# A change to a kernel

A Trainium2 kernel in raw Bass. Each change is traced through the code before it is run; then its result is given, and at the end why.

## The inputs

The reference program's inputs, by name, type and shape:

~~~text
x: float32 [16, 56, 128]
ctx_1024: float32 [16, 1500, 128]
mask_BxS2_bk0: bool [16, 1500]
mask_BxS_bk0: bool [16, 56]
g_xattn: float32 [2]
g_ffn: float32 [2]
L0_xattn_Wq: float32 [128, 1024]
L0_xattn_Wkv: float32 [128, 2048]
L0_xattn_Wout: float32 [1024, 128]
L0_xattn_bout: float32 [128]
L0_ffn_input_ids: int32 [2, 64]
L0_ffn_gate_w: float32 [16, 128]
L0_ffn_gate_b: float32 [16]
L0_ffn_w13: float32 [16, 128, 128]
L0_ffn_w2: float32 [16, 128, 64]
L0_ffn_w13_s: float32 [128, 128]
L0_ffn_w2_s: float32 [128, 64]
L1_xattn_Wq: float32 [128, 128]
L1_xattn_Wk: float32 [128, 128]
L1_xattn_Wv: float32 [128, 128]
L1_xattn_gru_wih: float32 [384, 128]
L1_xattn_gru_whh: float32 [384, 128]
L1_xattn_gru_bih: float32 [384]
L1_xattn_gru_bhh: float32 [384]
L1_xattn_slot_norm_w: float32 [128]
L1_xattn_input_norm_w: float32 [128]
L1_ffn_gate_w: float32 [128, 32]
L1_ffn_gate_b: float32 [32]
L1_ffn_w1: float32 [32, 128, 512]
L1_ffn_b1: float32 [32, 512]
L1_ffn_w2: float32 [32, 512, 128]
L1_ffn_b2: float32 [32, 128]
~~~

## The kernel

This version passes the check below. Parts that the changes do not touch are left out, as marked.

~~~python
from contextlib import ExitStack
import concourse.bass as bass
from concourse import mybir
F32 = mybir.dt.float32
BF16 = mybir.dt.bfloat16
I32 = mybir.dt.int32
U32 = mybir.dt.uint32
U8 = mybir.dt.uint8
ALU = mybir.AluOpType
ACT = mybir.ActivationFunctionType
AX = mybir.AxisListType
B, S, D, M = 16, 56, 128, 1500
T = B * S
HALF = T // 2
NT = T // 128
H, DH = 16, 64
QT = 128 // H
TILES = S // QT
BT = B * TILES
KB, KN = 4, M // 4
# ... lines 21 to 26 stand in the diff
GB = 8
GROUPS = B // GB
QB = GB // 2
QS = QB * S
ITERS = 3
PHASES = 2 * ITERS
KW = 129
WIDE = 96
E1, F1, TOP1, CAP = 32, 512, 2, 68
FC = F1 // 128
SLOTS = E1 * CAP
ST = SLOTS // 128
TRASH = SLOTS
EARLY = 8
def build_program(nc, t):
    with ExitStack() as ctx:
        def sb(name, shape, dt=F32):
            return ctx.enter_context(nc.sbuf_tensor(name, shape, dt))
        def sem(name):
            return ctx.enter_context(nc.semaphore(name))
        mean_w = sb("mean_w", [128, 128])
        ones = sb("ones", [128, 128])
        ones_b = sb("ones_b", [128, 128], BF16)
        ident = sb("ident", [128, 128])
        before = sb("before", [128, 128])
# ... lines 52 to 54 left out
        eps_rms = sb("eps_rms", [128, 1])
        key_w = sb("key_w", [CP, 1])
        gates_in = sb("gates_in", [128, 4])
# ... lines 58 to 65 stand in the diff
        G = folded[:, 0:H * 128].rearrange("p (h j) -> p h j", h=H)
        MO = folded[:, H * 128:].rearrange("p (h j) -> p h j", h=H)
        MS = sb("MS", [128, 128])
        ymean = sb("ymean", [128, B])
        meanT = sb("meanT", [128, B])
        sumsq = sb("sumsq", [CP, B, CC])
        rms = sb("rms", [CP, B, CC])
        rkey = sb("rkey", [CP, B, CC])
# ... lines 74 to 77 left out
        any_k = sb("any_k", [BT, 1])
        active = sb("active", [BT, KB])
        prefix = sb("prefix", [BT, KB])
# ... lines 81 to 93 stand in the diff
        w2s = sb("w2s", [F0, 128])
        sc0 = sb("sc0", [128, NT, E0])
        bi0 = sb("bi0", [128, NT, E0])
# ... lines 97 to 127 left out
        posk = sb("posk", [128, TOP1, NT])
        gidx = sb("gidx", [128, TOP1, NT], I32)
        sidx = sb("sidx", [128, TOP1, NT], I32)
# ... lines 131 to 175 stand in the diff
        A = [carve(CC * S, "work").rearrange("p (c s) -> p c s", c=CC) for _ in range(2)]
        UnN = carve(QB * 128, "work").rearrange("p (s d) -> p s d", s=QB)
# ... lines 178 to 181 left out
        late_w = region[:, :].rearrange("p (e c) -> p e c", c=2 * F1)
        xtok = folded[:, 0:T].rearrange("p (n d) -> p n d", n=NT)
# ... lines 184 to 189 stand in the diff
        lg, pr, posx = (carve(NT * E1, "work").rearrange("p (n e) -> p n e", n=NT) for _ in range(3))
# ... lines 191 to 203 stand in the diff
        ld_early = sem("ld_early")
        ld_late = [sem(f"ld_late{n}") for n in range((E1 - EARLY) // 4)]
        st_zero = sem("st_zero")
# ... lines 207 to 211 left out
        const = sem("const")
# ... lines 213 to 218 left out
        ln_sd = sem("ln_sd")
        ln_rec = sem("ln_rec")
        ln_out = sem("ln_out")
        x_new = sem("x_new")
        fold_mm = sem("fold_mm")
        fold_ev = sem("fold_ev")
# ... lines 225 to 251 stand in the diff
        o_mm = sem("o_mm")
        l_ok = sem("l_ok")
        acc_ok = sem("acc_ok")
        rl_ok = sem("rl_ok")
        on_ok = sem("on_ok")
# ... lines 257 to 263 stand in the diff
        sc0_ok = sem("sc0_ok")
        rt0 = sem("rt0")
# ... lines 266 to 328 left out
        def half(h):
            return slice(h * HALF, (h + 1) * HALF)
        def bcast(ap, n):
            return ap.unsqueeze(len(ap.shape)).to_broadcast([*ap.shape, n])
# ... lines 333 to 348 left out
        def _(sp):
            sp.dma_start(xT[:, :], t["xT"]).then_inc(ld_x, 16)
            for r in range(TILES):
                sp.dma_start(km8[r * B:(r + 1) * B, 0:M], t["kv_mask"]).then_inc(ld_mask, 16)
            sp.dma_start(qm8[:, :], t["q_mask"]).then_inc(ld_mask, 16)
            for dst, name in ((wqT, "wqT"), (wkT, "wkT"), (wvT, "wvT"), (wo, "wo")):
                sp.dma_start(dst, t[name]).then_inc(ld_attn, 16)
            ctx_b = t["ctx"].rearrange("b (p c) d -> b p (c d)", p=CP)
# ... lines 357 to 378 stand in the diff
                        sp.wait_ge(u_mm, (g * PHASES - 2) * QB + s + 1)
                    for p0, p1 in ((0, 112), (112, CP)):
                        sp.dma_start(keys[p0:p1, s, :, 0:128],
                                     ctx_b[g * GB + s, p0:p1, :].rearrange("p (c d) -> p c d", c=CC)).then_inc(ld_keys[s], 16)
                    sp.dma_start(keysT[:, s, :], t["ctxT"][g * GB + s]).then_inc(ld_keys[s], 16)
            sp.wait_ge(u_mm, GROUPS * PHASES * QB)
            for e in range(0, E1 - EARLY, 4):
                sp.dma_start(late_w[:, e:e + 4, :], t["w12"][:, EARLY + e:EARLY + e + 4, :]).then_inc(ld_late[e // 4], 16)
# ... lines 387 to 391 left out
            sp.wait_ge(out_s, 2 * NT)
            sp.dma_start(t["out"].rearrange("(n p) d -> p n d", p=128), xtok).then_inc(st_out, 16)
            sp.wait_ge(st_out, 16)
        @block.gpsimd
        def _(gp):
            gp.memset(mean_w[:, :], 1.0 / D).then_inc(const, 1)
            gp.memset(ones[:, :], 1.0).then_inc(const, 1)
            gp.memset(ones_b[:, :], 1.0).then_inc(const, 1)
# ... lines 400 to 418 stand in the diff
                    allow_small_or_imprecise_dtypes=True).then_inc(const, 1)
            gp.iota(btidx[:, :], pattern=[[0, 1]], base=0, channel_multiplier=1,
# ... lines 421 to 435 stand in the diff
                     (gates_in[:, 2:4], t["g_ffn"].to_broadcast([128, 2])),
                     (bout[:, :], t["bout"]), (gw0[:, :], t["gw0"]), (gb0[:, :], t["gb0"].to_broadcast([128, E0])),
                     (ws[:, :], t["ws"]), (w2s[:, :], t["w2s"]), (wq1[:, :], t["wq1"]), (wk1[:, :], t["wk1"]),
                     (wv1[:, :], t["wv1"]), (wih[:, :], t["wih"]), (whh[:, :], t["whh"]), (bih[:, :], t["bih"]),
                     (bhh[:, :], t["bhh"]), (wslot[:, :], t["wslot"]), (wkey[:, :], t["wkey"]), (gw1[:, :], t["gw1"]),
                     (gb1[:, :], t["gb1"].to_broadcast([128, E1])), (b1T[:, :, :], t["b1T"]), (b2T[:, :], t["b2T"])]
# ... lines 442 to 452 stand in the diff
                for s in range(GB):
                    if g:
                        gp.wait_ge(u_mm, (g * PHASES - 2) * QB + s + 1)
                    gp.tensor_copy(keys[:, s, :, 128:KW], rms[:, g * GB + s, :].unsqueeze(2)).then_inc(key_col, 1)
            def slot_squares(u, k):
# ... lines 458 to 463 stand in the diff
                    slot_squares(u + 1, 1 - w % 2)
                if w == PHASES - 1 and g + 1 < GROUPS:
# ... lines 466 to 479 left out
        def _(act):
            def ln(k):
                for h in range(2):
                    act.wait_ge(ln_cent, 2 * k + h + 1)
                    act.activation(sq[:, half(h)], cen[:, half(h)], ACT.Square).then_inc(ln_sq, 1)
                for h in range(2):
                    act.wait_ge(ln_var, 2 * k + h + 1)
                    act.activation(rstd[:, half(h)], ps[:, 2 + h, 0:HALF], ACT.Sqrt, bias=eps_ln[:, :]).then_inc(ln_sd, 1)
            act.wait_ge(const, CONSTS)
            ln(0)
            for f in range(2):
                for q in range(4):
# ... lines 492 to 523 stand in the diff
            for j in range(2 * (PAIRS + 1)):
                p = 128 if j // 2 < PAIRS else F0
# ... lines 526 to 528 left out
                act.activation(sg[j % 2][:p, :], ps[:p, 2 * (j % 2), 0:HALF], ACT.Silu).then_inc(e0_act, 1)
# ... lines 530 to 533 left out
            def exponentials(g, k, u, s):
# ... lines 535 to 538 left out
                for c in range(CC):
                    i = act.activation(A[a][:CP, c, :], ps[:CP, 2 + 2 * a + c // (CC // 2), c % (CC // 2) * S:(c % (CC // 2) + 1) * S],
                                       ACT.Exp, bias=nb[:, a, c:c + 1], scale=rkey[:, g * GB + k * QB + s, c:c + 1],
                                       accum_out=sm[:, a, c:c + 1])
# ... lines 543 to 570 left out
            for c in range(4):
                act.wait_ge(tok_mm, c + 1)
                j0, j1 = ((0, 4), (4, NT))[c % 2]
                dst = (xtok, rtok)[c // 2][:, j0:j1, :].rearrange("p n d -> p (n d)")
# ... lines 575 to 589 left out
        def _(v):
            def ln(k):
# ... lines 592 to 597 left out
                for h in range(2):
                    v.wait_ge(ln_rec, 2 * k + h + 1)
                    v.tensor_tensor(xln[:, half(h)], cen[:, half(h)], rstd[:, half(h)], ALU.mult).then_inc(ln_out, 1)
            def chain(signal):
                count = [0]
                def step(ins, wait=True):
                    count[0] += 1
# ... lines 605 to 614 stand in the diff
            step(v.tensor_reduce(act_q[:, :], keepq[:, :], AX.X, ALU.max))
            step(v.tensor_reduce(act_k[:, :], km8[:BT, 0:M].rearrange("p (k m) -> p k m", k=KB), AX.X, ALU.max))
# ... lines 617 to 620 left out
            for b in range(1, KB):
                step(v.tensor_tensor(prefix[:, b:b + 1], prefix[:, b - 1:b], active[:, b - 1:b], ALU.add))
# ... lines 623 to 628 stand in the diff
                step(v.tensor_scalar(lists_w[:, b, 1:2], btidx[:, :], float(KB), float(b), ALU.mult, ALU.add), wait=False)
# ... lines 630 to 636 stand in the diff
                v.tensor_scalar(hot_r[b][:BT, :], iota_r[:BT, :], rank[:, b:b + 1], active[:, b:b + 1],
                                ALU.is_equal, ALU.mult).then_inc(plan_hot, 1)
            v.tensor_tensor(keep_d[:BT, :].rearrange("p (b t q) -> p t b q", t=TILES, q=QT),
# ... lines 640 to 712 stand in the diff
            v.wait_ge(sc0_ok, 1)
            step(v.tensor_tensor(bi0[:, :, :], sc0[:, :, :], over_tiles(gb0[:, :]), ALU.add))
            for j in range(NT):
                step(v.max(top8[:, j, :], bi0[:, j, :]), wait=j == NT - 1)
            for j in range(NT):
                step(v.max_index(idx8[:, j, :], top8[:, j, :], bi0[:, j, :]), wait=j == NT - 1)
# ... lines 719 to 915 left out
        def _(pe):
# ... lines 917 to 928 left out
            for f, (left, right) in enumerate(((wqT, wkT), (wvT, wo))):
                for q in range(4):
                    if f:
                        pe.wait_ge(fold_ev, q + 1)
                    r0 = DH * (q % 2)
                    for m in range(4):
                        pair = 4 * (q // 2) + m
# ... lines 936 to 1004 stand in the diff
            for j in range(NT):
                mm = pe.matmul(ps[:, 4, j * E0:(j + 1) * E0], xln[:, j * 128:(j + 1) * 128], gw0[:, :], start=True, stop=True)
            mm.then_inc(lg0_mm, 1)
            pe.wait_ge(comb_ok, 1)
            for j in range(NT):
                c = j * 128
                for c0, c1 in ((c, min(c + 128, max(c, HALF))), (max(c, min(HALF, c + 128)), c + 128)):
                    if c1 > c0:
                        mm = pe.transpose(ps[:E0, 4 + c0 // HALF, c0 % HALF:c0 % HALF + c1 - c0],
# ... lines 1014 to 1019 stand in the diff
                if j >= 2:
                    pe.wait_ge(e0_up, j - 1)
# ... lines 1022 to 1030 left out
            def down(j):
# ... lines 1032 to 1037 left out
                pe.matmul(ps[:, 4 + h, 0:HALF], w, x, start=(pair == 0), stop=(pair == PAIRS),
                          skip_group_check=True).then_inc(e0_y, 1)
            last = 2 * (PAIRS + 1)
# ... lines 1041 to 1176 left out
            for c in range(5):
                if c >= 2:
                    pe.wait_ge(yt_ev, c - 1)
                for j in range(4 * c, min(4 * c + 4, ST)):
# ... lines 1181 to 1188 stand in the diff
    from concourse import mybir as _mybir
    from concourse.bass_utils import run_bass_kernel_spmd as _run
# ... lines 1191 to 1195 left out
    w13 = a["L0_ffn_w13"]
# ... lines 1197 to 1245 left out
~~~

## The check

Each version is built for the chip and then run in the instruction-level simulator with its race detector on. The run must end, and the outputs must be finite and agree with the reference within bounds. A version can fail by a data race, a semaphore race, a deadlock, NaN or inf, wrong values, a read of memory that it has not written, or a refusal by the build. The simulator fills memory that was never written with NaN and refuses most reads of bytes that still belong to an earlier tile. The race detector takes semaphore waits and drains, with what follows from them, as order. Queue order serves between TensorE's matmuls and transposes, except in the row-tile case below; on another engine it does not order a compute instruction's write after an earlier compute instruction's read, whatever the distance. It also counts as data races, when nothing orders them, two engines on one PSUM bank and 32-partition quadrant, reads included; two matmuls from different row tiles of one tiling mode into one bank and quadrant; and two Pool instructions in which different Q7 cores both read or both write the same 16 partitions, the cores being counted from each operand's start partition. A wait on an engine's compute instruction covers its earlier compute instructions. Most reads of SBUF or PSUM bytes last written under another tensor's name are refused, padding included.

## Change 1, to the kernel above

~~~diff
--- before.py
+++ after.py
@@ -21,6 +21,9 @@
 KP, KC = 125, 3
 ITEMS = BT * KB
 BIG = 1e30
+NOTHING = BT
+UNUSED = BT + 1
+KEY_BUFS = 4
 E0, F0, TOP0, ROUTE = 16, 64, 4, 2.5
 PAIRS = E0 // 2
 CP, CC = 125, 12
@@ -58,8 +61,7 @@
         gates = sb("gates", [128, 4])
         bout = sb("bout", [128, 1])
         xT = sb("xT", [128, T])
-        xln_p = sb("xln_p", [128, T + QT])
-        xln = xln_p[:, 0:T]
+        xln = sb("xln", [128, T])
         ln_tiles = sb("ln_tiles", [128, 3 * T])
         cen, sq, rstd = (ln_tiles[:, k * T:(k + 1) * T] for k in range(3))
         folded = sb("folded", [128, 2 * H * 128])
@@ -81,13 +83,22 @@
         rowsum = sb("rowsum", [BT, 1])
         rank = sb("rank", [BT, KB])
         firstc = sb("firstc", [BT, KB])
+        lastc = sb("lastc", [BT, KB])
         bstep = sb("bstep", [BT, TILES - 1])
         bidx = sb("bidx", [BT, 1])
         btidx = sb("btidx", [BT, 1])
-        lists_w = sb("lists_w", [BT, KB, 2], BF16)
+        lists_w = sb("lists_w", [BT, KB, 3], BF16)
         first_w = sb("first_w", [BT, KB, 128], BF16)
         item_n = sb("item_n", [1, 1], I32)
-        stat = sb("stat", [128, 8])
+        m_run = sb("m_run", [128, 1])
+        l_run = sb("l_run", [128, 1])
+        l_inv = sb("l_inv", [128, 1])
+        m_before = sb("m_before", [128, 2])
+        m_block = sb("m_block", [128, 2])
+        m_minus = sb("m_minus", [128, 2])
+        rescale = sb("rescale", [128, 2])
+        l_block = sb("l_block", [128, 2])
+        gate_bout = sb("gate_bout", [128, 1])
         gw0 = sb("gw0", [128, E0])
         gb0 = sb("gb0", [128, E0])
         ws = sb("ws", [128, 2 * F0])
@@ -131,45 +142,49 @@
         wk = sb("wk", [128, TOP1, NT])
         trash = sb("trash", [128, TOP1, NT])
         hT = [sb(f"hT{k}", [128, FC, CAP]) for k in range(2)]
-        hx = [sb(f"hx{k}", [128, FC, CAP]) for k in range(2)]
+        hx1 = sb("hx1", [128, FC, CAP])
         early_w = sb("early_w", [128, EARLY, 2 * F1])
         region = sb("region", [128, 24 * 2 * F1])
         work = sb("work", [128, 4 * CC * S + 7 * HALF])
-        used = {"region": 0, "work": 0}
+        used = {"region": 0, "work": 0, "early": 0}
+        early = early_w[:, :, :].rearrange("p e c -> p (e c)")
         def carve(n, where="region"):
-            tile = {"region": region, "work": work}[where]
+            tile = {"region": region, "work": work, "early": early}[where]
             used[where] += n
             assert used[where] <= tile.shape[1]
             return tile[:, used[where] - n:used[where]]
+        tilesT = carve(H * (T + 2 * QT)).rearrange("p (h s) -> p h s", h=H)
         wqT, wkT, wvT, wo = (carve(H // 2 * 128).rearrange("p (h i) -> p h i", i=128) for _ in range(4))
-        mctx = [carve(CC * 128) for _ in range(2)]
-        msq = [carve(CC * 128) for _ in range(2)]
-        ictx = [carve(KC * 128).rearrange("p (c d) -> p c d", c=KC) for _ in range(2)]
-        ictxT = [carve(KN) for _ in range(2)]
-        hot_r = [carve(ITEMS // 2).bitcast(BF16) for _ in range(KB)]
-        iota_r = carve(ITEMS)
-        keep_d = carve(BT * QT)
-        imask = [carve(96).bitcast(U8) for _ in range(2)]
-        km8 = carve(376).bitcast(U8)
+        msq2 = carve(2 * CC * 128)
+        msq = [msq2[:, k * CC * 128:(k + 1) * CC * 128] for k in range(2)]
+        zero = msq2[:, 0:SLOTS]
+        padd = [carve(CC // 2 * 128), carve(CC // 2 * 128, "work")]
         item_bt = carve(ITEMS + 2).bitcast(I32)
         item_blk = carve(ITEMS + 2).bitcast(I32)
-        w13 = carve(2 * E0 * F0).rearrange("p (g n) -> p g n", g=2)
-        w2p = carve(PAIRS * 128).rearrange("p (e d) -> p e d", e=PAIRS)
-        pair_sel = carve(PAIRS * 128).rearrange("p (e d) -> p e d", e=PAIRS)
-        combT = carve(T)
-        sg = [carve(HALF) for _ in range(2)]
-        hh = [carve(HALF) for _ in range(2)]
+        item_dst = carve(ITEMS + 2).bitcast(I32)
+        mctx = [carve(CC * 128, "early") for _ in range(KEY_BUFS)]
+        hot_r = [carve(ITEMS // 2, "early").bitcast(BF16) for _ in range(KB)]
+        iota_r = carve(ITEMS, "early")
+        km8 = carve(376, "early").bitcast(U8)
+        keep_d = carve(BT * QT, "work")
+        not_first = carve(ITEMS + 1, "work")
+        first_neg = carve(ITEMS + 1, "work")
+        mask_row = [carve(96, "work").bitcast(U8) for _ in range(2)]
+        mask_b = [carve(188, "work").bitcast(BF16) for _ in range(2)]
         Qk = [carve(128, "work") for _ in range(2)]
-        maskb = [carve(KN, "work") for _ in range(2)]
-        Sm = carve(KN, "work")
         P = carve(KN, "work")
         PT = carve(KC * 128, "work").rearrange("p (c r) -> p c r", c=KC)
         acc = carve(128, "work")
         On = carve(128, "work")
-        OT = carve(128, "work")
-        ybuf = carve((BT + 1) * QT, "work")
-        not_first = carve(ITEMS, "work")
-        first_neg = carve(ITEMS, "work")
+        ictx = [carve(KC * 128, w).rearrange("p (c d) -> p c d", c=KC) for w in ("region", "work")]
+        ictxT = [carve(KN, "work") for _ in range(2)]
+        used["early"] = 0
+        w13 = carve(2 * E0 * F0, "early").rearrange("p (g n) -> p g n", g=2)
+        w2p = carve(PAIRS * 128, "early").rearrange("p (e d) -> p e d", e=PAIRS)
+        pair_sel = carve(PAIRS * 128, "early").rearrange("p (e d) -> p e d", e=PAIRS)
+        combT = carve(T, "early")
+        sg = [carve(HALF, "early") for _ in range(2)]
+        hh = [carve(HALF, "early") for _ in range(2)]
         keys = region[:CP, 0:GB * CC * KW].rearrange("p (s c d) -> p s c d", s=GB, d=KW)
         keysT = region[:, GB * CC * KW:GB * CC * KW + GB * M].rearrange("p (s m) -> p s m", s=GB)
         used["work"] = 0
@@ -184,6 +199,7 @@
         rtok = folded[:, T:2 * T].rearrange("p (n d) -> p n d", n=NT)
         ysr = folded[:, 2 * T:2 * T + SLOTS].rearrange("p (n d) -> p n d", n=ST)
         xeT = ln_tiles[:, 0:SLOTS]
+        hx = [ln_tiles[:, SLOTS:SLOTS + FC * CAP].rearrange("p (c n) -> p c n", c=FC), hx1]
         used["work"] = 0
         xe = carve(SLOTS, "work").rearrange("p (n d) -> p n d", n=ST)
         ysT = carve(SLOTS, "work")
@@ -191,13 +207,13 @@
         oh = [carve(NT * E1, "work").rearrange("p (n e) -> p n e", n=NT) for _ in range(TOP1)]
         ohb = carve(NT * E1 // 2, "work").bitcast(BF16).rearrange("p (n e) -> p n e", n=NT)
         yg = early_w[:, 0:2, 0:T]
-        zero = early_w[:, 0:3, :].rearrange("p e c -> p (e c)")[:, 0:SLOTS]
         ps = ctx.enter_context(nc.psum_tensor("ps", [128, 8, 512], F32))
         ld_x = sem("ld_x")
         ld_attn = sem("ld_attn")
         ld_small = sem("ld_small")
         ld_mask = sem("ld_mask")
-        ld_mctx = [sem(f"ld_mctx{k}") for k in range(2)]
+        ld_mctx = [sem(f"ld_mctx{k}") for k in range(KEY_BUFS)]
+        ld_itemT = [sem(f"ld_itemT{k}") for k in range(2)]
         ld_item = [sem(f"ld_item{k}") for k in range(2)]
         ld_ffn0 = sem("ld_ffn0")
         ld_keys = [sem(f"ld_keys{s}") for s in range(GB)]
@@ -225,27 +241,27 @@
         fold_sum = sem("fold_sum")
         key_sq = sem("key_sq")
         key_ss = sem("key_ss")
+        key_add = sem("key_add")
         key_sum = sem("key_sum")
         mean_ev = sem("mean_ev")
         ymean_mm = sem("ymean_mm")
         ymean_ev = sem("ymean_ev")
         rk_sd = sem("rk_sd")
         rk_ok = sem("rk_ok")
+        qa_mm = sem("qa_mm")
+        qa_ev = sem("qa_ev")
         plan = sem("plan")
         plan_rs = sem("plan_rs")
         plan_rank = sem("plan_rank")
         plan_hot = sem("plan_hot")
         plan_list = sem("plan_list")
         items_ok = sem("items_ok")
-        qk_mm = sem("qk_mm")
-        qk_ev = sem("qk_ev")
+        q_tile = sem("q_tile")
         s_mm = sem("s_mm")
-        mask_ok = sem("mask_ok")
         s_max = sem("s_max")
         m_prev = sem("m_prev")
         m_new = sem("m_new")
         m_neg = sem("m_neg")
-        alpha_ok = sem("alpha_ok")
         p_exp = sem("p_exp")
         pt_mm = sem("pt_mm")
         pt_ev = sem("pt_ev")
@@ -257,7 +273,8 @@
         ot_mm = sem("ot_mm")
         ot_ev = sem("ot_ev")
         y_mm = sem("y_mm")
-        y_ok = sem("y_ok")
+        pair_ok = sem("pair_ok")
+        y_keep = sem("y_keep")
         keep_mm = sem("keep_mm")
         res0 = sem("res0")
         lg0_mm = sem("lg0_mm")
@@ -357,22 +374,27 @@
             def load_batch(dst, b, done):
                 for p0, p1 in ((0, 112), (112, CP)):
                     sp.dma_start(dst[p0:p1, :], ctx_b[bass.ds(b, 1), p0:p1, :].rearrange("a p c -> (a p) c")).then_inc(done, 16)
-            for k in range(2):
+            for k in range(KEY_BUFS):
                 load_batch(mctx[k], k, ld_mctx[k])
-            with sp.Fori(1, B // 2) as i:
-                for k in range(2):
-                    sp.wait_ge(mean_ev, i * 2 + k - 1)
-                    load_batch(mctx[k], i * 2 + k, ld_mctx[k])
+            with sp.Fori(1, B // KEY_BUFS) as i:
+                for k in range(KEY_BUFS):
+                    sp.wait_ge(key_sq, i * KEY_BUFS + (k - KEY_BUFS + 1))
+                    sp.wait_ge(key_add, i * KEY_BUFS + (k - KEY_BUFS + 1))
+                    load_batch(mctx[k], i * KEY_BUFS + k, ld_mctx[k])
             sp.wait_ge(items_ok, 1)
             n = sp.value_load(item_n[0:1, 0:1], min_val=1, max_val=ITEMS)
+            def load_item(j, k):
+                blk = sp.value_load(item_blk[0:1, bass.ds(j, 1)], min_val=0, max_val=B * KB - 1)
+                sp.wait_ge(s_mm, j + 1)
+                sp.dma_start(ictxT[k], t["ctxT_blk"][bass.ds(blk, 1), :, :].rearrange("a p c -> (a p) c")).then_inc(ld_itemT[k], 16)
+                sp.dma_start(mask_row[k][0:1, 0:KN], t["kv_blk"][bass.ds(blk, 1), :]).then_inc(ld_itemT[k], 16)
+                sp.wait_ge(o_mm, j + 1)
+                sp.dma_start(ictx[k][:KP, :, :], t["ctx_blk"][bass.ds(blk, 1), :, :].rearrange("a (p c) d -> (a p) c d", c=KC)).then_inc(ld_item[k], 16)
             with sp.Fori(0, (n + 1) // 2) as i:
                 for k in range(2):
-                    sp.wait_ge(y_ok, i * 2 + k + 1)
-                    blk = sp.value_load(item_blk[0:1, bass.ds(i * 2 + k, 1)], min_val=0, max_val=B * KB - 1)
-                    sp.dma_start(ictx[k][:KP, :, :], t["ctx_blk"][bass.ds(blk, 1), :, :].rearrange("a (p c) d -> (a p) c d", c=KC)).then_inc(ld_item[k], 16)
-                    sp.dma_start(ictxT[k], t["ctxT_blk"][bass.ds(blk, 1), :, :].rearrange("a p c -> (a p) c")).then_inc(ld_item[k], 16)
-                    sp.dma_start(imask[k][:, 0:KN], t["kv_blk"][bass.ds(blk, 1), :].to_broadcast([128, KN])).then_inc(ld_item[k], 16)
-            sp.wait_ge(x_new, 4)
+                    load_item(sp.snap(i * 2 + k), k)
+            load_item(sp.snap((n + 1) // 2 * 2), 0)
+            sp.wait_ge(y_mm, 2)
             for g in range(GROUPS):
                 for s in range(GB):
                     if g:
@@ -400,19 +422,14 @@
             gp.memset(eps_ln[:, :], 1e-5).then_inc(const, 1)
             gp.memset(eps_rms[:, :], 1e-6).then_inc(const, 1)
             gp.memset(key_w[:, :], 1.0 / M).then_inc(const, 1)
-            gp.memset(pair_sel, 0.0).then_inc(const, 1)
             gp.memset(ident[:, :], 0.0).then_inc(const, 1)
-            gp.wait_ge(const, 8)
+            gp.wait_ge(const, 7)
             gp.affine_select(out=ident[:, :], in_=ident[:, :], compare_op=ALU.not_equal, fill=1.0, base=0,
                              pattern=[[-1, 128]], channel_multiplier=1).then_inc(const, 1)
             gp.affine_select(out=before[:, :], in_=ones[:, :], compare_op=ALU.is_gt, fill=0.0, base=0,
                              pattern=[[1, 128]], channel_multiplier=-1).then_inc(const, 1)
             gp.affine_select(out=bstep[:, :], in_=ones[:BT, 0:TILES - 1], compare_op=ALU.is_ge, fill=0.0,
                              base=-B, pattern=[[-B, TILES - 1]], channel_multiplier=1).then_inc(const, 1)
-            gp.affine_select(out=pair_sel[:E0].rearrange("p e (a i) -> p e a i", a=2),
-                             in_=pair_sel[:E0].rearrange("p e (a i) -> p e a i", a=2),
-                             compare_op=ALU.not_equal, fill=1.0, base=0,
-                             pattern=[[-2, PAIRS], [-1, 2], [0, F0]], channel_multiplier=1).then_inc(const, 1)
             gp.iota(iota_e[:, :], pattern=[[1, E1]], base=0, channel_multiplier=0,
                     allow_small_or_imprecise_dtypes=True).then_inc(const, 1)
             gp.iota(iota_r, pattern=[[1, ITEMS]], base=0, channel_multiplier=0,
@@ -421,15 +438,19 @@
                     allow_small_or_imprecise_dtypes=True).then_inc(const, 1)
             gp.iota(trash[:, :, :], pattern=[[NT * 128, TOP1], [128, NT]], base=TRASH, channel_multiplier=1,
                     allow_small_or_imprecise_dtypes=True).then_inc(const, 1)
-            gp.memset(item_bt[0:1, :], BT).then_inc(const, 1)
+            gp.memset(item_bt[0:1, :], NOTHING).then_inc(const, 1)
             gp.memset(item_blk[0:1, :], 0).then_inc(const, 1)
-            gp.wait_ge(const, 18)
+            gp.memset(item_dst[0:1, :], UNUSED).then_inc(const, 1)
+            gp.memset(not_first, 0.0).then_inc(const, 1)
+            gp.memset(first_neg, 0.0).then_inc(const, 1)
+            gp.memset(acc, 0.0).then_inc(const, 1)
+            gp.memset(On, 0.0).then_inc(const, 1)
+            gp.memset(m_run[:, :], 0.0).then_inc(const, 1)
+            gp.memset(l_run[:, :], 0.0).then_inc(const, 1)
+            gp.memset(zero, 0.0).then_inc(const, 1)
+            gp.memset(tilesT[:, :, T:T + 2 * QT], 0.0).then_inc(const, 1)
+            gp.wait_ge(const, CONSTS - 1)
             gp.tensor_copy(before_b[:, :], before[:, :]).then_inc(const, 1)
-            gp.memset(ybuf, 0.0).then_inc(const, 1)
-            gp.memset(acc, 0.0).then_inc(const, 1)
-            gp.memset(stat[:, :], 0.0).then_inc(const, 1)
-            gp.memset(zero, 0.0).then_inc(const, 1)
-            gp.memset(xln_p[:, T:T + QT], 0.0).then_inc(const, 1)
             gp.wait_ge(const, CONSTS)
             gp.dma_start(xe_dram[0:SLOTS, :].rearrange("(p n) d -> p (n d)", p=128), zero).then_inc(st_zero, 16)
             small = [(gates_in[:, 0:2], t["g_xattn"].to_broadcast([128, 2])),
@@ -442,11 +463,36 @@
             assert len(small) == SMALL
             for dst, src in small:
                 gp.dma_start(dst, src).then_inc(ld_small, 16)
+            with gp.Fori(0, B // KEY_BUFS) as i:
+                for k in range(KEY_BUFS):
+                    gp.wait_ge(ld_mctx[k], i * 32 + 32)
+                    gp.wait_ge(key_sum, i * KEY_BUFS + (k + 1))
+                    gp.tensor_tensor(padd[k % 2][:CP, :], mctx[k][:CP, 0:CC // 2 * 128], mctx[k][:CP, CC // 2 * 128:], ALU.add).then_inc(key_add, 1)
+            gp.wait_ge(key_sq, B)
+            gp.wait_ge(key_add, B)
+            gp.wait_ge(plan_list, 1)
             gp.dma_start(w13, t["w13"]).then_inc(ld_ffn0, 16)
             gp.dma_start(w2p, t["w2p"]).then_inc(ld_ffn0, 16)
-            gp.wait_ge(st_zero, 16)
-            gp.dma_start(early_w[:, :, :], t["w12"][:, 0:EARLY, :]).then_inc(ld_early, 16)
-            gp.wait_ge(x_new, 4)
+            gp.memset(pair_sel, 0.0).then_inc(pair_ok, 1)
+            gp.wait_ge(pair_ok, 1)
+            gp.affine_select(out=pair_sel[:E0].rearrange("p e (a i) -> p e a i", a=2),
+                             in_=pair_sel[:E0].rearrange("p e (a i) -> p e a i", a=2),
+                             compare_op=ALU.not_equal, fill=1.0, base=0,
+                             pattern=[[-2, PAIRS], [-1, 2], [0, F0]], channel_multiplier=1).then_inc(pair_ok, 1)
+            gp.wait_ge(items_ok, 1)
+            gp.wait_ge(qa_ev, 2 * H)
+            n = gp.value_load(item_n[0:1, 0:1], min_val=1, max_val=ITEMS)
+            def item_queries(j, k, loads):
+                bt = gp.value_load(item_bt[0:1, bass.ds(j, 1)], min_val=0, max_val=BT)
+                gp.wait_ge(ld_itemT[k], loads)
+                gp.wait_ge(s_mm, j + 1)
+                gp.tensor_scalar(mask_b[k][0:1, 0:KN], mask_row[k][0:1, 0:KN], -1.0, BIG, ALU.add, ALU.mult)
+                gp.tensor_copy(Qk[k].rearrange("p (h q) -> p h q", h=H), tilesT[:, :, bass.ds(bt * QT, QT)]).then_inc(q_tile, 1)
+            item_queries(0, 0, 32)
+            with gp.Fori(0, (n + 1) // 2) as i:
+                item_queries(gp.snap(i * 2 + 1), 1, i * 32 + 32)
+                item_queries(gp.snap(i * 2 + 2), 0, i * 32 + 64)
+            gp.wait_ge(y_mm, 2)
             gp.memset(qT_all, 0.0).then_inc(q_pad, 1)
             gp.wait_ge(rk_sd, 1)
             def key_rms(g):
@@ -458,6 +504,8 @@
                 gp.wait_ge(sl_ok, u + 1)
                 gp.tensor_tensor(sq1, slots_x[:, k, :], slots_x[:, k, :], ALU.mult).then_inc(q_sq, 1)
             key_rms(0)
+            gp.wait_ge(x_new, 4)
+            gp.dma_start(early_w[:, :, :], t["w12"][:, 0:EARLY, :]).then_inc(ld_early, 16)
             slot_squares(0, 0)
             def phase(g, w, u):
                 if prepares(g, w):
@@ -492,32 +540,41 @@
                     act.wait_ge(fold_mm, 4 * f + q + 1)
                     dst = (G, MO)[f].rearrange("p (m a) j -> p a m j", a=2)[:, q % 2, 4 * (q // 2):4 * (q // 2) + 4, :]
                     act.activation(dst, ps[:, 4 + q, :].rearrange("p (m j) -> p m j", m=4), ACT.Copy, scale=(DH ** -0.5 if f == 0 else 1.0)).then_inc(fold_ev, 1)
-            def square(k, loaded):
-                act.wait_ge(ld_mctx[k], loaded)
-                act.activation(msq[k][:CP, :], mctx[k][:CP, :], ACT.Square).then_inc(key_sq, 1)
-            for k in range(2):
-                square(k, 32)
-            with act.Fori(1, B // 2) as i:
-                for k in range(2):
-                    act.wait_ge(key_ss, i * 2 + k - 1)
-                    square(k, i * 32 + 32)
-            act.wait_ge(key_ss, B)
+            act.wait_ge(st_zero, 16)
+            with act.Fori(0, B // KEY_BUFS) as i:
+                for k in range(KEY_BUFS):
+                    b = act.snap(i * KEY_BUFS + k)
+                    for h in range(2):
+                        act.wait_ge(qa_mm, b * 2 + (h + 1))
+                        act.copy(tilesT[:, bass.ds(b, 1), half(h)], ps[:, h, 0:HALF].unsqueeze(1)).then_inc(qa_ev, 1)
+                    act.wait_ge(ld_mctx[k], i * 32 + 32)
+                    act.wait_ge(key_ss, b + 1)
+                    act.activation(msq[k % 2][:CP, :], mctx[k][:CP, :], ACT.Square).then_inc(key_sq, 1)
+            act.wait_ge(key_ss, B + 2)
             act.activation(rms[:, :, :], sumsq[:, :, :], ACT.Sqrt, bias=eps_rms[:CP, :], scale=1.0 / D).then_inc(rk_sd, 1)
             act.wait_ge(ld_small, 16 * SMALL)
             act.activation(gates[:, :], gates_in[:, :], ACT.Tanh).then_inc(gates_ok, 1)
+            def probabilities(j, k):
+                act.wait_ge(m_neg, j + 1)
+                act.activation(rescale[:, k:k + 1], m_before[:, k:k + 1], ACT.Exp, bias=m_minus[:, k:k + 1])
+                act.activation(P, ps[:, k, 0:KN], ACT.Exp, bias=m_minus[:, k:k + 1],
+                               accum_out=l_block[:, k:k + 1]).then_inc(p_exp, 1)
+            def keep_result(j):
+                dst = act.value_load(item_dst[0:1, bass.ds(j, 1)], min_val=0, max_val=UNUSED)
+                act.wait_ge(ot_mm, j + 1)
+                act.copy(tilesT[:, :, bass.ds(dst * QT, QT)], ps[:, 4, 0:128].rearrange("p (h q) -> p h q", h=H)).then_inc(ot_ev, 1)
             act.wait_ge(items_ok, 1)
             n = act.value_load(item_n[0:1, 0:1], min_val=1, max_val=ITEMS)
+            probabilities(0, 0)
             with act.Fori(0, (n + 1) // 2) as i:
                 for k in range(2):
-                    act.wait_ge(qk_mm, i * 2 + k + 1)
-                    act.copy(Qk[k], ps[:, 0, 0:128]).then_inc(qk_ev, 1)
-                    act.wait_ge(m_neg, i * 2 + k + 1)
-                    act.activation(stat[:, 4:5], stat[:, 3:4], ACT.Exp, bias=stat[:, 2:3]).then_inc(alpha_ok, 1)
-                    act.activation(P, Sm, ACT.Exp, bias=stat[:, 2:3], accum_out=stat[:, 5:6]).then_inc(p_exp, 1)
-                    act.wait_ge(pt_mm, i * 2 + k + 1)
+                    j = act.snap(i * 2 + k)
+                    act.wait_ge(pt_mm, j + 1)
+                    act.wait_ge(o_mm, j + 2)
                     act.copy(PT[:KP].rearrange("p c r -> p (c r)"), ps[:KP, 2, 0:KC * 128]).then_inc(pt_ev, 1)
-                    act.wait_ge(ot_mm, i * 2 + k + 1)
-                    act.copy(OT, ps[:, 4, 0:128]).then_inc(ot_ev, 1)
+                    probabilities(j + 1, 1 - k)
+                    keep_result(j)
+            keep_result(act.snap((n + 1) // 2 * 2))
             ln(1)
             act.wait_ge(lg0_mm, 1)
             act.activation(sc0[:, :, :].rearrange("p n e -> p (n e)"), ps[:, 4, 0:NT * E0], ACT.Sigmoid).then_inc(sc0_ok, 1)
@@ -605,10 +662,17 @@
                     ins.then_inc(signal, 1)
                     if wait:
                         v.wait_ge(signal, count[0])
+                step.count = count
                 return step
             v.wait_ge(const, CONSTS)
             v.wait_ge(ld_x, 16)
             ln(0)
+            v.sem_inc(key_ss, 2)
+            v.sem_inc(key_sum, 2)
+            v.sem_inc(s_mm, 2)
+            v.sem_inc(o_mm, 2)
+            v.sem_inc(on_ok, 1)
+            v.sem_inc(ot_ev, 1)
             step = chain(plan)
             v.wait_ge(ld_mask, 16 * (TILES + 1))
             step(v.tensor_copy(keepq[:, :], qm8[:, :]))
@@ -623,6 +687,10 @@
             v.tensor_reduce(rowsum[:, :], active[:, :], AX.X, ALU.add).then_inc(plan_rs, 1)
             step(v.tensor_scalar(firstc[:, :], prefix[:, :], 0.0, None, ALU.is_equal))
             step(v.tensor_tensor(firstc[:, :], firstc[:, :], active[:, :], ALU.mult))
+            step(v.tensor_tensor(lastc[:, :], prefix[:, :], active[:, :], ALU.add))
+            v.wait_ge(plan_rs, 1)
+            step(v.tensor_scalar(lastc[:, :], lastc[:, :], rowsum[:, 0:1], None, ALU.is_equal))
+            step(v.tensor_tensor(lastc[:, :], lastc[:, :], active[:, :], ALU.mult))
             step(v.tensor_reduce(bidx[:, :], bstep[:, :], AX.X, ALU.add))
             step(v.scalar_tensor_tensor(btidx[:, :], bidx[:, :], -float(B), btidx[:, :], ALU.mult, ALU.add))
             for b in range(KB):
@@ -630,7 +698,9 @@
                 step(v.tensor_copy(first_w[:, b, :], firstc[:, b:b + 1].to_broadcast([BT, 128])), wait=False)
             step(v.scalar_tensor_tensor(btidx[:, :], btidx[:, :], float(TILES), bidx[:, :], ALU.mult, ALU.add))
             for b in range(KB):
-                step(v.tensor_scalar(lists_w[:, b, 0:1], btidx[:, :], float(-BT), None, ALU.add))
+                step(v.tensor_scalar(lists_w[:, b, 0:1], btidx[:, :], -float(NOTHING), None, ALU.add), wait=False)
+                step(v.tensor_scalar(lists_w[:, b, 2:3], btidx[:, :], -float(UNUSED), lastc[:, b:b + 1], ALU.add, ALU.mult))
+            assert step.count[0] == PLAN_LISTS
             v.wait_ge(plan_rank, 2)
             step(v.tensor_scalar(rank[:, :], prefix[:, :], ps[:BT, 2, 0:1], None, ALU.add))
             for b in range(KB):
@@ -640,73 +710,70 @@
                             bcast(ident[:BT, 0:BT].rearrange("p (t b) -> p t b", t=TILES), QT),
                             keepq[:, :].unsqueeze(1).unsqueeze(1).to_broadcast([BT, TILES, B, QT]), ALU.mult).then_inc(plan_hot, 1)
             v.wait_ge(plan_list, 1)
-            step(v.tensor_scalar(item_bt[0:1, 0:ITEMS], ps[0:1, 4, 0:ITEMS], float(BT), None, ALU.add))
+            step(v.tensor_scalar(item_bt[0:1, 0:ITEMS], ps[0:1, 4, 0:ITEMS], float(NOTHING), None, ALU.add))
+            step(v.tensor_scalar(item_dst[0:1, 1:ITEMS + 1], ps[0:1, 2, 8:8 + ITEMS], float(UNUSED), None, ALU.add))
             step(v.tensor_copy(item_blk[0:1, 0:ITEMS], ps[0:1, 5, 0:ITEMS]))
-            step(v.tensor_scalar(not_first, ps[:, 6, 0:ITEMS], -1.0, 1.0, ALU.mult, ALU.add))
-            step(v.tensor_scalar(first_neg, ps[:, 6, 0:ITEMS], -BIG, None, ALU.mult))
+            step(v.tensor_scalar(not_first[:, 0:ITEMS], ps[:, 6, 0:ITEMS], -1.0, 1.0, ALU.mult, ALU.add))
+            step(v.tensor_scalar(first_neg[:, 0:ITEMS], ps[:, 6, 0:ITEMS], -BIG, None, ALU.mult))
             v.tensor_scalar(item_n[:, :], ps[0:1, 2, 1:2], 1.0, None, ALU.max).then_inc(items_ok, 1)
-            def key_sums(k, b):
-                v.wait_ge(key_sq, b + 1)
-                v.tensor_reduce(sumsq[:, bass.ds(b, 1), :], msq[k][:CP, :].rearrange("p (a c d) -> p a c d", a=1, d=D),
-                                AX.X, ALU.add).then_inc(key_ss, 1)
-                v.wait_ge(key_sum, b + 1)
-                v.tensor_copy(meanT[:, bass.ds(b, 1)], ps[:, (3, 1)[k], 0:1]).then_inc(mean_ev, 1)
+            v.wait_ge(fold_ev, 8)
+            v.tensor_reduce(MS[:, :], MO.rearrange("p h j -> p j h"), AX.X, ALU.add).then_inc(fold_sum, 1)
             with v.Fori(0, B // 2) as i:
                 for k in range(2):
-                    key_sums(k, v.snap(i * 2 + k))
-            v.wait_ge(rk_sd, 1)
-            v.reciprocal(rkey[:, :, :], rms[:, :, :]).then_inc(rk_ok, 1)
-            v.wait_ge(fold_ev, 8)
-            v.tensor_reduce(MS[:, :], MO.rearrange("p h j -> p j h"), AX.X, ALU.add).then_inc(fold_sum, 1)
-            v.wait_ge(ymean_mm, 1)
-            v.tensor_copy(ymean[:, :], ps[:, 7, 0:B]).then_inc(ymean_ev, 1)
+                    b = v.snap(i * 2 + k)
+                    v.wait_ge(key_sq, b + 1)
+                    v.tensor_reduce(sumsq[:, bass.ds(b, 1), :], msq[k][:CP, :].rearrange("p (a c d) -> p a c d", a=1, d=D),
+                                    AX.X, ALU.add).then_inc(key_ss, 1)
+            v.wait_ge(key_sum, B + 2)
+            v.tensor_copy(meanT[:, :], ps[:, 3, 0:B]).then_inc(mean_ev, 1)
+            def block_maximum(j, k):
+                v.wait_ge(s_mm, j + 3)
+                v.scalar_tensor_tensor(m_before[:, k:k + 1], m_run[:, :], not_first[:, bass.ds(j, 1)],
+                                       first_neg[:, bass.ds(j, 1)], ALU.mult, ALU.add).then_inc(m_prev, 1)
+                v.tensor_reduce(m_block[:, k:k + 1], ps[:, k, 0:KN], AX.X, ALU.max).then_inc(s_max, 1)
+                v.wait_ge(m_prev, j + 1)
+                v.wait_ge(s_max, j + 1)
+                v.tensor_tensor(m_run[:, :], m_block[:, k:k + 1], m_before[:, k:k + 1], ALU.max).then_inc(m_new, 1)
+                v.wait_ge(m_new, j + 1)
+                v.tensor_scalar(m_minus[:, k:k + 1], m_run[:, :], -1.0, None, ALU.mult).then_inc(m_neg, 1)
+            def accumulate(j, k):
+                v.wait_ge(p_exp, j + 1)
+                v.scalar_tensor_tensor(l_run[:, :], l_run[:, :], rescale[:, k:k + 1], l_block[:, k:k + 1],
+                                       ALU.mult, ALU.add).then_inc(l_ok, 1)
+                v.wait_ge(l_ok, j + 1)
+                v.reciprocal(l_inv[:, :], l_run[:, :]).then_inc(rl_ok, 1)
+                v.wait_ge(o_mm, j + 3)
+                v.scalar_tensor_tensor(acc, acc, rescale[:, k:k + 1], ps[:, 3, 0:128],
+                                       ALU.mult, ALU.add).then_inc(acc_ok, 1)
+                v.wait_ge(acc_ok, j + 1)
+                v.wait_ge(rl_ok, j + 1)
+                v.tensor_scalar(On, acc, l_inv[:, :], None, ALU.mult).then_inc(on_ok, 1)
             n = v.value_load(item_n[0:1, 0:1], min_val=1, max_val=ITEMS)
-            v.sem_inc(y_ok, 2)
+            block_maximum(0, 0)
             with v.Fori(0, (n + 1) // 2) as i:
                 for k in range(2):
                     j = v.snap(i * 2 + k)
-                    bt = v.value_load(item_bt[0:1, bass.ds(j, 1)], min_val=0, max_val=BT)
-                    v.wait_ge(ld_item[k], i * 48 + 48)
-                    v.tensor_scalar(maskb[k], imask[k][:, 0:KN], -1.0, BIG, ALU.add, ALU.mult).then_inc(mask_ok, 1)
-                    v.wait_ge(mask_ok, j + 1)
-                    v.wait_ge(s_mm, j + 1)
-                    v.scalar_tensor_tensor(stat[:, 3:4], stat[:, 0:1], not_first[:, bass.ds(j, 1)],
-                                           first_neg[:, bass.ds(j, 1)], ALU.mult, ALU.add).then_inc(m_prev, 1)
-                    v.tensor_tensor_reduce(Sm, ps[:, 1, 0:KN], maskb[k], 1.0, -3e38, ALU.add, ALU.max,
-                                           stat[:, 7:8]).then_inc(s_max, 1)
-                    v.wait_ge(m_prev, j + 1)
-                    v.wait_ge(s_max, j + 1)
-                    v.tensor_tensor(stat[:, 0:1], stat[:, 7:8], stat[:, 3:4], ALU.max).then_inc(m_new, 1)
-                    v.wait_ge(m_new, j + 1)
-                    v.tensor_scalar(stat[:, 2:3], stat[:, 0:1], -1.0, None, ALU.mult).then_inc(m_neg, 1)
-                    v.wait_ge(alpha_ok, j + 1)
-                    v.wait_ge(p_exp, j + 1)
-                    v.scalar_tensor_tensor(stat[:, 1:2], stat[:, 1:2], stat[:, 4:5], stat[:, 5:6],
-                                           ALU.mult, ALU.add).then_inc(l_ok, 1)
-                    v.wait_ge(l_ok, j + 1)
-                    v.reciprocal(stat[:, 6:7], stat[:, 1:2]).then_inc(rl_ok, 1)
-                    v.wait_ge(o_mm, j + 1)
-                    v.scalar_tensor_tensor(acc, acc, stat[:, 4:5], ps[:, 3, 0:128],
-                                           ALU.mult, ALU.add).then_inc(acc_ok, 1)
-                    v.wait_ge(acc_ok, j + 1)
-                    v.wait_ge(rl_ok, j + 1)
-                    v.tensor_scalar(On, acc, stat[:, 6:7], None, ALU.mult).then_inc(on_ok, 1)
-                    v.wait_ge(y_mm, j + 1)
-                    v.tensor_copy(ybuf[:, bass.ds(bt * QT, QT)], ps[:, 5, 0:QT]).then_inc(y_ok, 1)
-            v.wait_ge(y_ok, ((n + 1) // 2) * 2 + 2)
+                    block_maximum(j + 1, 1 - k)
+                    accumulate(j, k)
+            keep, base, part = cen, sq, rstd
+            v.wait_ge(rk_sd, 1)
+            v.reciprocal(rkey[:, :, :], rms[:, :, :]).then_inc(rk_ok, 1)
             v.wait_ge(gates_ok, 1)
-            v.wait_ge(ymean_ev, 1)
+            v.wait_ge(ymean_mm, 1)
+            step = chain(y_keep)
+            step(v.tensor_copy(ymean[:, :], ps[:, 7, 0:B]), wait=False)
+            step(v.tensor_tensor(gate_bout[:, :], bout[:, :], gates[:, 0:1], ALU.mult), wait=False)
             v.wait_ge(keep_mm, 1)
-            y = ybuf[:, 0:T]
-            y3 = y.rearrange("p (b s) -> p b s", b=B)
-            step = chain(res0)
-            step(v.tensor_tensor(y3, y3, bcast(ymean[:, :], S), ALU.subtract))
-            step(v.tensor_tensor(y[:, half(0)], y[:, half(0)], ps[:, 6, 0:HALF], ALU.mult), wait=False)
-            step(v.tensor_tensor(y[:, half(1)], y[:, half(1)], ps[:, 7, 0:HALF], ALU.mult))
-            step(v.tensor_tensor(y3, y3, bcast(ymean[:, :], S), ALU.add))
-            step(v.tensor_scalar(y, y, bout[:, 0:1], gates[:, 0:1], ALU.add, ALU.mult))
             for h in range(2):
-                v.tensor_tensor(xT[:, half(h)], xT[:, half(h)], y[:, half(h)], ALU.add).then_inc(x_new, 1)
+                step(v.tensor_scalar(keep[:, half(h)], ps[:, h, 0:HALF], gates[:, 0:1], None, ALU.mult), wait=(h == 1))
+            step(v.tensor_scalar(base, keep, -1.0, gates[:, 0:1], ALU.mult, ALU.add))
+            base3 = base.rearrange("p (b s) -> p b s", b=B)
+            step(v.tensor_tensor(base3, base3, bcast(ymean[:, :], S), ALU.mult))
+            step(v.scalar_tensor_tensor(base, base, gate_bout[:, :], xT[:, :], ALU.add, ALU.add))
+            for h in range(2):
+                v.wait_ge(y_mm, h + 1)
+                step(v.tensor_tensor(part[:, half(h)], ps[:, 5 + h, 0:HALF], keep[:, half(h)], ALU.mult))
+                v.tensor_tensor(xT[:, half(h)], part[:, half(h)], base[:, half(h)], ALU.add).then_inc(x_new, 1)
             v.wait_ge(x_new, 2)
             ln(1)
             step = chain(rt0)
@@ -936,69 +1003,75 @@
                         mm = pe.matmul(ps[:, 4 + q, m * 128:(m + 1) * 128], left[r0:r0 + DH, pair, :],
                                        right[r0:r0 + DH, pair, :], start=True, stop=True)
                     mm.then_inc(fold_mm, 1)
-            pe.wait_ge(plan_rs, 1)
-            pe.wait_ge(ln_sd, 1)
-            pe.matmul(ps[:BT, 2, 0:1], before[:BT, 0:BT], rowsum[:, :], start=True, stop=True).then_inc(plan_rank, 1)
-            pe.matmul(ps[0:1, 2, 1:2], ones[:BT, 0:1], rowsum[:, :], start=True, stop=True).then_inc(plan_rank, 1)
-            pe.wait_ge(plan_hot, KB)
-            pe.wait_ge(plan, PLAN_LISTS)
             pe.wait_ge(fold_ev, 8)
-            for bank, left in ((4, lambda b: lists_w[:, b, 0:1]), (5, lambda b: lists_w[:, b, 1:2]), (6, lambda b: first_w[:, b, :])):
-                rows = 128 if bank == 6 else 1
-                for b in range(KB):
-                    mm = pe.matmul(ps[:rows, bank, 0:ITEMS], left(b), hot_r[b][:BT, :], start=(b == 0), stop=(b == KB - 1))
-            mm.then_inc(plan_list, 1)
-            def key_mean(k, loaded):
-                pe.wait_ge(ld_mctx[k], loaded)
-                for c in range(CC):
-                    mm = pe.matmul(ps[:, (3, 1)[k], 0:1], mctx[k][:CP, c * 128:(c + 1) * 128], key_w[:, :],
-                                   start=(c == 0), stop=(c == CC - 1))
+            pe.wait_ge(ln_out, 2)
+            for b in range(B):
+                pe.wait_ge(key_add, b + 1)
+                for h in range(2):
+                    if b:
+                        pe.wait_ge(qa_ev, 2 * b - 1 + h)
+                    pe.matmul(ps[:, h, 0:HALF], G[:, b, :], xln[:, half(h)], start=True, stop=True).then_inc(qa_mm, 1)
+                    for c in range(h * CC // 4, (h + 1) * CC // 4):
+                        mm = pe.matmul(ps[:, 3, b:b + 1], padd[b % 2][:CP, c * 128:(c + 1) * 128], key_w[:, :],
+                                       start=(c == 0), stop=(c == CC // 2 - 1), skip_group_check=True)
                 mm.then_inc(key_sum, 1)
-            pe.wait_ge(ln_sd, 2)
-            for k in range(2):
-                key_mean(k, 32)
-            with pe.Fori(1, B // 2) as i:
-                for k in range(2):
-                    pe.wait_ge(mean_ev, i * 2 + k - 1)
-                    key_mean(k, i * 32 + 32)
-            pe.wait_ge(mean_ev, B)
+                if b == 0:
+                    pe.wait_ge(plan_rs, 1)
+                    pe.matmul(ps[:BT, 2, 0:1], before[:BT, 0:BT], rowsum[:, :], start=True, stop=True).then_inc(plan_rank, 1)
+                    pe.matmul(ps[0:1, 2, 1:2], ones[:BT, 0:1], rowsum[:, :], start=True, stop=True).then_inc(plan_rank, 1)
+                if b == 2:
+                    pe.wait_ge(plan_hot, KB)
+                    pe.wait_ge(plan, PLAN_LISTS)
+                    for bank, col, left in ((4, 0, lambda b: lists_w[:, b, 0:1]), (5, 0, lambda b: lists_w[:, b, 1:2]),
+                                            (2, 8, lambda b: lists_w[:, b, 2:3]), (6, 0, lambda b: first_w[:, b, :])):
+                        rows = 128 if bank == 6 else 1
+                        for blk in range(KB):
+                            mm = pe.matmul(ps[:rows, bank, col:col + ITEMS], left(blk), hot_r[blk][:BT, :],
+                                           start=(blk == 0), stop=(blk == KB - 1))
+                    mm.then_inc(plan_list, 1)
+            pe.wait_ge(items_ok, 1)
             pe.wait_ge(fold_sum, 1)
+            pe.wait_ge(mean_ev, 1)
             pe.matmul(ps[:, 7, 0:B], MS[:, :], meanT[:, :], start=True, stop=True).then_inc(ymean_mm, 1)
-            pe.wait_ge(items_ok, 1)
-            pe.wait_ge(ln_out, 2)
+            def item_scores(j, k, loads):
+                pe.wait_ge(ld_itemT[k], loads)
+                pe.wait_ge(q_tile, j + 1)
+                pe.matmul(ps[:, k, 0:KN], Qk[k], ictxT[k], start=True, stop=False)
+                pe.matmul(ps[:, k, 0:KN], ones_b[0:1, :], mask_b[k][0:1, 0:KN], start=False, stop=True).then_inc(s_mm, 1)
+            def transpose_result(j):
+                pe.wait_ge(on_ok, j + 1)
+                pe.wait_ge(ot_ev, j + 1)
+                pe.matmul(ps[:, 4, 0:128], On, ident[:, :], start=True, stop=True).then_inc(ot_mm, 1)
             n = pe.value_load(item_n[0:1, 0:1], min_val=1, max_val=ITEMS)
+            item_scores(0, 0, 32)
             with pe.Fori(0, (n + 1) // 2) as i:
                 for k in range(2):
                     j = pe.snap(i * 2 + k)
-                    bt = pe.value_load(item_bt[0:1, bass.ds(j, 1)], min_val=0, max_val=BT)
-                    pe.wait_ge(y_ok, j + 2)
-                    for h in range(H):
-                        mm = pe.matmul(ps[:, 0, h * QT:(h + 1) * QT], G[:, h, :],
-                                       xln_p[:, bass.ds(bt * QT, QT)], start=True, stop=True)
-                    mm.then_inc(qk_mm, 1)
-                    pe.wait_ge(qk_ev, j + 1)
-                    pe.wait_ge(ld_item[k], i * 48 + 48)
-                    pe.matmul(ps[:, 1, 0:KN], Qk[k], ictxT[k], start=True, stop=True).then_inc(s_mm, 1)
                     pe.wait_ge(p_exp, j + 1)
                     for c in range(KC):
                         mm = pe.transpose(ps[:KP, 2, c * 128:(c + 1) * 128],
                                           P.rearrange("p (m c) -> p c m", c=KC)[:, c, :], ident[:, :])
                     mm.then_inc(pt_mm, 1)
+                    item_scores(j + 1, 1 - k, i * 32 + (32, 64)[k])
+                    transpose_result(j)
                     pe.wait_ge(pt_ev, j + 1)
+                    pe.wait_ge(ld_item[k], i * 16 + 16)
                     for c in range(KC):
                         mm = pe.matmul(ps[:, 3, 0:128], PT[:KP, c, :], ictx[k][:KP, c, :], start=(c == 0), stop=(c == KC - 1))
                     mm.then_inc(o_mm, 1)
-                    pe.wait_ge(on_ok, j + 1)
-                    pe.transpose(ps[:, 4, 0:128], On, ident[:, :]).then_inc(ot_mm, 1)
-                    pe.wait_ge(ot_ev, j + 1)
-                    for h in range(H):
-                        mm = pe.matmul(ps[:, 5, 0:QT], MO[:, h, :], OT[:, h * QT:(h + 1) * QT], start=(h == 0), stop=(h == H - 1))
-                    mm.then_inc(y_mm, 1)
+            last = pe.snap((n + 1) // 2 * 2)
+            transpose_result(last)
             pe.wait_ge(plan_hot, KB + 1)
-            pe.wait_ge(ymean_ev, 1)
+            pe.wait_ge(p_exp, last + 1)
             for h in range(2):
-                mm = pe.matmul(ps[:, 6 + h, 0:HALF], ones[:BT, :], keep_d[:BT, half(h)], start=True, stop=True)
+                mm = pe.matmul(ps[:, h, 0:HALF], ones[:BT, :], keep_d[:BT, half(h)], start=True, stop=True)
             mm.then_inc(keep_mm, 1)
+            pe.wait_ge(ot_ev, last + 2)
+            for h in range(2):
+                for head in range(H):
+                    mm = pe.matmul(ps[:, 5 + h, 0:HALF], MO[:, head, :], tilesT[:, head, half(h)],
+                                   start=(head == 0), stop=(head == H - 1))
+                mm.then_inc(y_mm, 1)
             ln(1)
             pe.wait_ge(ld_small, 16 * SMALL)
             pe.wait_ge(ln_out, 4)
@@ -1014,6 +1087,7 @@
                                           msk[c0 - c:c1 - c, j, :], ident[c0 - c:c1 - c, c0 - c:c1 - c])
             mm.then_inc(combT_mm, 1)
             pe.wait_ge(ld_ffn0, 32)
+            pe.wait_ge(pair_ok, 2)
             def shares(j):
                 pair, h = divmod(j, 2)
                 p = 128 if pair < PAIRS else F0
@@ -1181,8 +1255,8 @@
                     mm = pe.transpose(ps[:, 6 + c % 2, j % 4 * 128:(j % 4 + 1) * 128], ysT[:, j * 128:(j + 1) * 128], ident[:, :])
                 mm.then_inc(yt_mm, 1)
 SMALL = 20
-CONSTS = 24
-PLAN_LISTS = 27
+CONSTS = 26
+PLAN_LISTS = 34
 def kernel(**inputs):
     import numpy as np
     import concourse.bacc as _bacc
~~~

### Trace

1. The diff, in its order:
   - Constants: NOTHING=112, UNUSED=113, KEY_BUFS=4. Buffers: `xln` loses its padding, `stat` is split, and `lastc` and `gate_bout` are new.
   - Carving: `tilesT`, `msq2`, `padd[0]`, three item lists and `ictx[0]` go in `region`. `mctx`, `hot_r` and the FFN weights go in `early_w`. `hx[0]` goes in `ln_tiles`.
   - Semaphores: `key_add`, `qa_*`, `q_tile`, `ld_itemT`, `pair_ok` and `y_keep` are new. `y_ok`, `qk_*`, `mask_ok` and `alpha_ok` are removed.
   - SP: four-deep key loads, `load_item` with one extra trip, and keys after `y_mm` 2.
   - Pool: constants, pair sums, selector and item queries; `early_w` is loaded after `x_new` 4.
   - ACT: `tilesT` copies, squares, exponentials and results.
   - DVE: pre-increments, lists, pipelined maximum and accumulation, and the residual.
   - PE: queries for all tokens, pipelined items, and the output product over `tilesT`.
   - CONSTS=26, PLAN_LISTS=34.

2. Do the counts fit? The memsets before the first wait make 7. Three selects give 10, four iotas 14, and nine later memsets after the two old item memsets give 25 (`CONSTS - 1`). `before_b` makes 26. The plan adds three `lastc` steps and four list steps, so 27+7=34. Both agree.

3. Space, in floats per partition.
   - `region` holds 24576. `tilesT` ends at 14592, the weights at 18688, `msq2` at 21760, `padd[0]` at 22528, and the three lists of 450 at 23878. `ictx[0]` ends at 24262.
   - `work` holds 4·672+7·448=5824. Its running ends are 768, 1664, 2562, 2754, 3130, 3386, 3761, 4145, 4401, 4785 and 5535.
   - `early` holds 8192. The first layout ends at 7864 and the second at 6784.
   - Every carve fits.

4. Key pipeline: can a buffer be overwritten early?
   - For batch b, SP waits `key_sq` and `key_add` at b-3, so batch b-4 has been squared and added. The first reload, b=4, needs 1. The last, b=15, needs 12.
   - Pool waits `key_sum` at b+1. With `v.sem_inc(key_sum, 2)` that means PE has finished b-2, which frees `padd[b%2]`.
   - ACT waits `key_ss` at b+1, likewise preloaded by 2, which frees `msq`.
   - `zero` aliases `msq2`, and `act.wait_ge(st_zero, 16)` precedes the first square.
   - No overlap remains here.

5. Could PE's increments meet waits meant for the pre-increments? The first PE increment of `key_sum` follows `key_add`, which itself waits for `key_sum`≥1 and so for DVE. `s_mm` is incremented after `q_tile`, which waits `s_mm`≥1. `o_mm` follows `p_exp`, hence `m_neg` from DVE after its pre-increments. ACT's `ot_ev` follows a PE wait on it. All four are ordered.

6. PSUM in the query loop: PE waits `qa_ev` at 2b-1+h before bank h. For b=1 the values are 1 and 2; for b=15 they are 29 and 30. Each means that half of the previous batch was copied out. Bank 3 holds mean columns after `ln_out` 2. A start clears bits and not data (the Trainium skill, "PSUM — Partial Sum Buffer"), so completed columns survive. The plan lists share bank 2 after `plan_hot`, by which time DVE has read the rank. This closes.

7. Item pipeline, j=0, 1, L-1, with L=2·ceil(n/2).
   - Scores j+1 write bank 1-k after `p_exp` j+1. That follows DVE's maximum and ACT's exponential of j-1.
   - Bank 3: `transpose_result(j)` waits `on_ok` j+1, so accumulation j-1 has read it.
   - `On` is rewritten only after `o_mm` j+3, later in PE order than its transpose.
   - PT waits `o_mm` j+2, so the product j-1 is done.
   - `rescale[k]` is rewritten after `m_neg` j+2, which follows accumulation j-1.
   - `transpose_result(0)` reads the zeroed `On`, and result 0 goes to slot UNUSED. Index L≤448 fits `not_first` (449) and `item_dst` (450).
   - These accesses are ordered.

8. Tail: PE waits `p_exp` L+1 before banks 0 and 1, and `ot_ev` L+2 (1 pre-increment + L+1 copies) before reading `tilesT`. DVE waits `y_mm` h+1 before bank 5+h, while PE may write bank 6. The banks differ, so there is no collision.

9. Early layout: `w13` lands over `mctx` after `key_sq` 16 and `key_add` 16; hot matrices are protected by `plan_list`. The big `early_w` load follows `x_new` 4, after the first FFN residual by its former use as the guard of the keys loads. The FFN lines between are left out.

10. Who waits for each item load? The removed loop loaded items 0..L-1, and its consumers waited on every load. The new SP code adds `load_item(sp.snap((n + 1) // 2 * 2), 0)`, which is item L.
   - Its `ictxT` and mask are covered by Pool's and PE's waits for the extra scores.
   - Its last DMA writes `ictx[0]` and increments `ld_item[0]`. PE waits only `pe.wait_ge(ld_item[k], i * 16 + 16)` inside the loop.
   - For n=2 the loads for items 0 and 2 raise `ld_item[0]` to 32, while PE waits only for 16. For L items in general the total is 16·(L/2+1), while the greatest wait is 16·L/2.
   - The final transfer is therefore never awaited.

11. Do those bytes get another use? `ictx[0]` is `region` floats 23878..24262, partitions 0..124. `keysT` begins at 8·12·129=12384; slot 7 covers 22884..24384 and contains all of `ictx[0]`. SP passes `sp.wait_ge(y_mm, 2)` and issues `sp.dma_start(keysT[:, s, :], ...)` for g=0, s=7 with no further wait.

12. Does `y_mm` imply that the stray load landed? Its chain goes through `ot_ev`, `on_ok`, `o_mm` and `p_exp` up to item L's scores, which need `ld_itemT` and not `ld_item`. Nothing in it waits for the stray DMA. Being on the same queue does not help: the Trainium skill, "DMA: Bandwidth & Descriptors", says data writes of two DMAs are not ordered, and that the same queue is no substitute for the completion semaphore. Two writes to the same SBUF bytes are unordered for every n.

13. Weighing: counts, space, pre-increments and PSUM handovers hold. The extra load of `ictx[0]` against `keysT[:, 7, :]` is a write-write conflict on every schedule as far as declared order goes. Timing would probably give right values, so the race detector should be what objects. The forecast is a data race; the remaining doubt is whether two DMAs of one queue are counted.

Verdict before the run: it fails with a data race (chance of passing: 14 in 100).

### Result

The version failed with a data race.

~~~text
RaceCondition: Single-core race (core 0)
WRITE(region) without proper synchronization with prior op WRITE(region) that updates ld_item0 to 176, but this WRITE only waited on ld_item0 >= 160. Both are SDMA packets (numbered per (queue, engine) ring, over the whole run, in the order their producers registered them): prior is packets on HWDGE queue of SP (qSPDynamicHW) engines 0,1,2,3,4 (#107 on engine 0); current is packets on HWDGE queue of SP (qSPDynamicHW) engines 0,1,2,3,4,5,6,7,8,9,10,11,12,13,14,15 (#131 on engine 0): the two DMAs spray these bytes over their engines differently (or the simulator does not know which engine moves  [cut]
Prior Instruction I-254 :  SP DMACopy wait:S[o_mm]>=R[SP_tmp_242] out=[dt.float32@region_set+23878:[[24576, 125], [1, 384]], R64[SP_bcreg0_lo:SP_bcreg0_hi]] in=[dt.float32@in_ctx_blk_set:R[SP_tmp_247][[384, 125], [1, 384]], R64[SP_bcreg0_lo:SP_bcreg0_hi]] queue=qSPDynamicHW mode=Copy oob_is_err=True cce_op=AluOpType.bypass single_packet=False ant_dge_precooked=True  update:S[ld_item0]+=16
Current Instruction I-279 :  SP DMACopy out=[dt.float32@region_set+22884:[[24576, 128], [1, 1500]]] in=[dt.float32@in_ctxT_set+1344000:[[1500, 128], [1, 1500]]] queue=qSPDynamicHW mode=Copy oob_is_err=True cce_op=AluOpType.bypass single_packet=False ant_dge_precooked=True  update:S[ld_keys7]+=16
~~~

## Trying a fix

Steps 10 to 12 found this: prior I-254 is the `ictx[0]` load at `region` 23878, raising `ld_item0` to 176; current I-279 loads `keysT` slot 7 from 22884. The awaited 160 gives L=20. Item L needs scores, but no `ictx`, so that transfer should go.

~~~diff
--- before.py
+++ after.py
@@ -384,15 +384,16 @@
             sp.wait_ge(items_ok, 1)
             n = sp.value_load(item_n[0:1, 0:1], min_val=1, max_val=ITEMS)
-            def load_item(j, k):
+            def load_item(j, k, product=True):
                 blk = sp.value_load(item_blk[0:1, bass.ds(j, 1)], min_val=0, max_val=B * KB - 1)
                 sp.wait_ge(s_mm, j + 1)
                 sp.dma_start(ictxT[k], t["ctxT_blk"][bass.ds(blk, 1), :, :].rearrange("a p c -> (a p) c")).then_inc(ld_itemT[k], 16)
                 sp.dma_start(mask_row[k][0:1, 0:KN], t["kv_blk"][bass.ds(blk, 1), :]).then_inc(ld_itemT[k], 16)
-                sp.wait_ge(o_mm, j + 1)
-                sp.dma_start(ictx[k][:KP, :, :], t["ctx_blk"][bass.ds(blk, 1), :, :].rearrange("a (p c) d -> (a p) c d", c=KC)).then_inc(ld_item[k], 16)
+                if product:
+                    sp.wait_ge(o_mm, j + 1)
+                    sp.dma_start(ictx[k][:KP, :, :], t["ctx_blk"][bass.ds(blk, 1), :, :].rearrange("a (p c) d -> (a p) c d", c=KC)).then_inc(ld_item[k], 16)
             with sp.Fori(0, (n + 1) // 2) as i:
                 for k in range(2):
                     load_item(sp.snap(i * 2 + k), k)
-            load_item(sp.snap((n + 1) // 2 * 2), 0)
+            load_item(sp.snap((n + 1) // 2 * 2), 0, product=False)
             sp.wait_ge(y_mm, 2)
             for g in range(GROUPS):
~~~

`ld_item[0]` now ends at 16·L/2, exactly PE's greatest wait, and PE's products precede `y_mm` 2, so every `ictx` write and read is ordered before `keysT`. The extra `ictxT` and mask loads keep their waits, and the dropped SP wait guarded only the dropped transfer. No count or space changes. The remaining risk is a second fault in left-out phase or FFN lines, such as reuse of `early_w`; a pass is more likely. Chance of passing: 77 in 100.

The patched version passed the check.

The run confirms the forecast: the only unconsumed transfer is gone, no second fault appeared, and `ld_item[0]` ends at the total that PE awaits. The patch cures the fault and adds no order. It gives up only the extra `ictx[0]` load and its `o_mm` wait; the extra scores and the item pipeline stay. The patched version was not run on a chip.

## Why change 1 failed

The deciding rule is in the Trainium skill, "DMA: Bandwidth & Descriptors": issuing both DMAs from one engine does not order a DMA's write after an earlier DMA's write, and is no substitute for a wait on the completion semaphore. Before the change every item load had a consumer that waited for it, so the later waits before the keys loads covered them all. A chip is exposed too, since a late item write could overwrite the new keys; whether it ever lands that late was not run.

The trace in hindsight. The first forecast was right. Step 10 decided it, by setting 16·(L/2+1) against 16·L/2; steps 11 and 12 supplied the overlap and the missing order.

Step 7 has a wrong column: "`rescale[k]` is rewritten after `m_neg` j+2". `probabilities(j + 1, 1 - k)` writes column 1-k there, the column that accumulation j-1 read; the order holds.

Step 9 rested on left-out lines for what `x_new` 4 covers. The failing run settles step 13's doubt for this pair: two DMAs from SP's queue, spread over different engines, do count as a race. The patched version passed, so the check found no second fault behind the first.

To carry over. When a pipelined loop gains a peeled extra trip, compare each semaphore's final total with the greatest wait on it, DMA by DMA. An unconsumed load still has to be known complete before its buffer's bytes are read or written again, under the same view or another, or else not be issued at all.
